# A change to a kernel

A Trainium2 kernel in raw Bass. Each change is traced through the code before it is run; then its result is given, and at the end why.

## The inputs

From the reference program:

~~~python
kernel_name = 'mk_sandwich_d1_jaxref_r4_96e569'
~~~

The reference program's inputs, by name, type and shape:

~~~text
L0_attn_hidden_states: float32 [16, 512, 512]
L0_attn_Wq: float32 [512, 512]
L0_attn_bq: float32 [512]
L0_attn_Wk: float32 [512, 512]
L0_attn_bk: float32 [512]
L0_attn_Wv: float32 [512, 512]
L0_attn_bv: float32 [512]
L0_attn_Wo: float32 [512, 512]
L0_attn_bo: float32 [512]
L0_ffn_gate_w: float32 [1408, 512]
L0_ffn_up_w: float32 [1408, 512]
L0_ffn_down_w: float32 [512, 1408]
L0_ffn_gate_s: float32 [1408]
L0_ffn_up_s: float32 [1408]
L0_ffn_down_s: float32 [512]
~~~

## The kernel

This version passes the check below. Parts that the changes do not touch are left out, as marked.

~~~python
from contextlib import ExitStack
import numpy as np
import concourse.bass as bass
from concourse import mybir
F32 = mybir.dt.float32
F16 = mybir.dt.float16
I32 = mybir.dt.int32
ALU = mybir.AluOpType
ACT = mybir.ActivationFunctionType
AX = mybir.AxisListType
RMAX = bass.bass_isa.ReduceOp.max
P = 128
NB, T, C = 16, 512, 512
H, DH = 32, 16
NT = T // P
NC = C // P
INTER = 1408
NI = INTER // P
EPS = 1e-5
EXPONENT_BITS = 0x7F800000
HG = 4
NG = H // HG
SLOT = 64
SHIFT_UNIT = 32768.0
NU = 2 * NT
def held(engine, value):
    return value if isinstance(value, int) else engine.to_reg(value)
def wait_if_any(engine, semaphore, value):
    if not isinstance(value, int) or value > 0:
        engine.wait_ge(semaphore, value)
def power_of_two_scales(dve, nc, link, largest_all, power, scale, unscale, reduced):
    dve.wait_ge(reduced, 1)
    link(nc.vector.tensor_scalar(power, largest_all, 2.0 ** -60, 2.0 ** 60, ALU.max, ALU.min))
    link(nc.vector.tensor_scalar(power.bitcast(I32), power.bitcast(I32), EXPONENT_BITS, None, ALU.bitwise_and))
    link(nc.vector.reciprocal(scale, power))
    link(nc.vector.tensor_scalar(scale, scale, 4.0, None, ALU.mult))
    link(nc.vector.tensor_scalar(unscale, power, 0.25, None, ALU.mult))
def attention_phase(nc, x, wT, bias, rope_cos, rope_sin, x1):
    ctx = ExitStack()
    with ctx:
        def sb(name, shape, dt=F32):
            return ctx.enter_context(nc.sbuf_tensor(name, shape, dt))
        def pb(name, shape, dt=F32):
            return ctx.enter_context(nc.psum_tensor(name, shape, dt))
        def sem(name):
            return ctx.enter_context(nc.semaphore(name))
        w_hi = sb("w_hi", [P, 4, NC, C], F16)
        w_lo = sb("w_lo", [P, 4, NC, C], F16)
        bias_sb = sb("bias_sb", [P, 4, C])
        cos_sb = sb("cos_sb", [P, NT, DH])
        sin_sb = sb("sin_sb", [P, NT, DH])
        ident = sb("ident", [P, P])
        ident16 = sb("ident16", [P, P], F16)
        causal = sb("causal", [P, T])
        neg_half = sb("neg_half", [P, NT])
        largest = sb("largest", [P, 8])
        largest_all = sb("largest_all", [P, 4])
        power = sb("power", [P, 4])
        scale = sb("scale", [P, 4])
        unscale = sb("unscale", [P, 4])
        exp_scale = sb("exp_scale", [P, 1])
        out_unscale = sb("out_unscale", [P, 1])
        xn = sb("xn", [P, NT, C])
        xr = sb("xr", [P, NT, C])
        xT_hi = sb("xT_hi", [P, NC, T], F16)
        xT_lo = sb("xT_lo", [P, NC, T], F16)
        aT_hi = sb("aT_hi", [P, NC, T], F16)
        aT_lo = sb("aT_lo", [P, NC, T], F16)
        qs = sb("qs", [P, NT, H, SLOT], F16)
        ks = sb("ks", [P, NT, H, SLOT], F16)
        vs = sb("vs", [P, NT, H, 32])
        biased = sb("biased", [P, 2, C])
        turned = sb("turned", [P, 2, C])
        roped = sb("roped", [P, 3, C])
        qT = sb("qT", [P, 2, 2, T], F16)
        qmT = sb("qmT", [P, 2, 2, T], F16)
        kTz = [sb(f"kTz{j}", [P, 3, 2, T], F16) for j in range(2)]
        probs = sb("probs", [P, NT, HG, T])
        row_max = sb("row_max", [P, 2, NT, HG])
        shift = sb("shift", [P, NT, HG])
        oT = sb("oT", [P, T])
        recip = sb("recip", [P, NT, HG])
        attn = sb("attn", [P, NT, C])
        stats = sb("stats", [P, NT, 6])
        mv = sb("mv", [P, NT, 2])
        var = sb("var", [P, NT])
        rstd = sb("rstd", [P, NT])
        stats1 = sb("stats1", [P, NT, 6])
        mv1 = sb("mv1", [P, NT, 2])
        var1 = sb("var1", [P, NT])
        rstd1 = sb("rstd1", [P, NT])
        ring = pb("ring", [P, 4, 512])
        narrow = pb("narrow", [P, 2, 512])
        av = pb("av", [P, T])
        turn = pb("turn", [P, T])
        turn16 = turn[:, :].bitcast(F16).rearrange("p (a t) -> p a t", a=2)
        weights_in = sem("weights_in")
        tables_in = sem("tables_in")
        consts = sem("consts")
        largest_ready = sem("largest_ready")
        largest_reduced = sem("largest_reduced")
        setup_step = sem("setup_step")
        setup_done = sem("setup_done")
        x_in = sem("x_in")
        xr_in = sem("xr_in")
        x1_out = sem("x1_out")
        var_ready = sem("var_ready")
        rstd_ready = sem("rstd_ready")
        ln1_step = sem("ln1_step")
        xn_ready = sem("xn_ready")
        narrow_full = sem("narrow_full")
        narrow_free = sem("narrow_free")
        xT_hi_done = sem("xT_hi_done")
        aT_hi_done = sem("aT_hi_done")
        k_and_q_biased = sem("k_and_q_biased")
        turned_done = sem("turned_done")
        roped_done = sem("roped_done")
        qk_hi = sem("qk_hi")
        qk_lo = sem("qk_lo")
        turn_full = sem("turn_full")
        turn_read_act = sem("turn_read_act")
        turn_read_dve = sem("turn_read_dve")
        shift_step = sem("shift_step")
        shift_ready = sem("shift_ready")
        v_full = sem("v_full")
        v_read = sem("v_read")
        st_full = sem("st_full")
        st_read = sem("st_read")
        masked = sem("masked")
        av_done = sem("av_done")
        oT_ready = sem("oT_ready")
        recip_done = sem("recip_done")
        out_full = sem("out_full")
        out_read = sem("out_read")
        out_step = sem("out_step")
        projected_normed = sem("projected_normed")
        var1_ready = sem("var1_ready")
        rstd1_ready = sem("rstd1_ready")
        x1_ready = sem("x1_ready")
        NS = NG * NU
        AHEAD = NU + 5
        START = -2 * NU
        FRONT = NC + 2 * NT
        FRONT_AT = NS - AHEAD
        FRONT_SLOTS = NS - FRONT_AT - 2
        N_NARROW = FRONT + 2 * NS
        V_AT = {START: [(0, c) for c in range(NC)]}
        V_AT |= {START + n - NC + 1: [divmod(n, NC)] for n in range(NC, NT * NC)}
        A_AT = {3 * NU + 2: 0, 5 * NU + 2: 1, 7 * NU + 2: 2}
        WEIGH_LAG = 6
        QT_OF_UNIT = (2, 2, 3, 3, 1, 1, 0, 0)
        def transposes_at(w):
            g, u = divmod(w, NU)
            out = []
            if w == START:
                out.append(("q", 0))
            if u == 1 and g + 2 < NG:
                out.append(("k", g + 2))
            if w in A_AT:
                out.append(("a", A_AT[w]))
            if u == 3 and g + 3 < NG:
                out.append(("q", g + 3))
            if u == 5 and 0 <= g + 1 < NG:
                out.append(("m", g + 1))
            if u == 7 and g >= 1:
                out.append(("o", g - 1))
            return out
        turn_uses = [use for w in range(START, NS) for use in transposes_at(w)] + [("o", NG - 1), ("a", NC - 1)]
        N_TURN = len(turn_uses)
        def read_by(kinds, use):
            return sum(kind in kinds for kind, _ in turn_uses[:use])
        BY_ACT, BY_DVE = read_by("qmk", N_TURN), read_by("koa", N_TURN)
        def weighed_at(w):
            n = (w - WEIGH_LAG) // 2
            return n if n >= 0 and w % 2 == 0 and n < NG * NT else None
        def unit_of_maximum(s):
            g, u = divmod(s, NU)
            return g, QT_OF_UNIT[u], u % 2
        block = ctx.enter_context(nc.Block())
        @block.sync
        def _(sp):
            for n in range(4):
                sp.dma_start(probs[:, n, :, :], wT[n]).then_inc(weights_in, 16)
            for n in range(4):
                sp.dma_start(bias_sb[:, n, :], bias[n]).then_inc(tables_in, 16)
            sp.dma_start(cos_sb[:, :, :], rope_cos).then_inc(tables_in, 16)
            sp.dma_start(sin_sb[:, :, :], rope_sin).then_inc(tables_in, 16)
            sp.dma_start(xn[:, :, :], x[0, :, :, :]).then_inc(x_in, 16)
            sp.dma_start(xr[:, :, :], x[0, :, :, :]).then_inc(xr_in, 16)
            def sequence(i, last):
                if not last:
                    sp.wait_ge(narrow_full, N_NARROW * i + NC)
                    sp.dma_start(xn[:, :, :], x[i + 1, :, :, :]).then_inc(x_in, 16)
                if not isinstance(i, int) or i > 0:
                    sp.wait_ge(x1_ready, i)
                    sp.dma_start(x1[i - 1, :, :, :], xr[:, :, :]).then_inc(x1_out, 16)
                    sp.wait_ge(x1_out, 16 * i)
                    sp.dma_start(xr[:, :, :], x[i, :, :, :]).then_inc(xr_in, 16)
            sequence(0, False)
            with sp.Fori(1, NB - 1) as i:
                sequence(i, False)
            sequence(NB - 1, True)
            sp.wait_ge(x1_ready, NB)
            sp.dma_start(x1[NB - 1, :, :, :], xr[:, :, :]).then_inc(x1_out, 16)
            sp.wait_ge(x1_out, 16 * NB)
        @block.gpsimd
        def _(pool):
            nc.gpsimd.memset(ident[:, :], 0.0).then_inc(consts, 1)
            nc.gpsimd.memset(ident16[:, :], 0.0).then_inc(consts, 1)
            nc.gpsimd.memset(causal[:, :], 0.0).then_inc(consts, 1)
            nc.gpsimd.memset(neg_half[:, :], -0.5).then_inc(consts, 1)
            pool.wait_ge(consts, 4)
            for m in (ident, ident16):
                nc.gpsimd.affine_select(out=m[:, :], in_=m[:, :], compare_op=ALU.not_equal, fill=1.0, base=0,
                                        pattern=[[-1, P]], channel_multiplier=1).then_inc(consts, 1)
            tri = causal[:, T - P:T]
            nc.gpsimd.affine_select(out=tri, in_=tri, compare_op=ALU.is_ge, fill=-1e38, base=0,
                                    pattern=[[-1, P]], channel_multiplier=1).then_inc(consts, 1)
            pool.wait_ge(largest_ready, 1)
            nc.gpsimd.partition_all_reduce(largest_all[:, :], largest[:, 0:4], P, RMAX).then_inc(largest_reduced, 1)
            def inverse_root(i, ready, v, out, done):
                pool.wait_ge(ready, i + 1)
                nc.gpsimd.tensor_tensor(out, v, neg_half[:, :], ALU.pow).then_inc(done, 1)
            def turn_pairs(i, n):
                t = n % NT
                pool.wait_ge(k_and_q_biased, 2 * NT * i + n + 1)
                a = biased[:, n % 2, :].rearrange("p (h d) -> p h d", h=H)
                o = turned[:, n % 2, :].rearrange("p (h d) -> p h d", h=H)
                s = sin_sb[:, t:t + 1, :]
                half = DH // 2
                nc.gpsimd.tensor_tensor(o[:, :, 0:half], a[:, :, half:DH],
                                        s[:, :, 0:half].broadcast_to([P, H, half]), ALU.mult)
                nc.gpsimd.tensor_tensor(o[:, :, half:DH], a[:, :, 0:half],
                                        s[:, :, half:DH].broadcast_to([P, H, half]), ALU.mult).then_inc(turned_done, 1)
            def mask(i, n):
                kt = n % NT
                exps_done = held(pool, NS * i + 2 * n + 2)
                pool.wait_ge(consts, 7)
                pool.wait_ge(st_read, exps_done)
                d = probs[:, kt, :, P * kt:P * kt + P]
                nc.gpsimd.affine_select(out=d, in_=d, compare_op=ALU.is_ge, fill=0.0, base=0,
                                        pattern=[[0, HG], [1, P]], channel_multiplier=-1).then_inc(masked, 1)
            def residual(i):
                pool.wait_ge(xr_in, 16 * (i + 1))
                for t in range(NT):
                    pool.wait_ge(projected_normed, NT * i + t + 1)
                    last = nc.gpsimd.tensor_tensor(xr[:, t, :], xr[:, t, :], attn[:, t, :], ALU.add)
                last.then_inc(x1_ready, 1)
            def sequence(i, last):
                if not isinstance(i, int) or i > 0:
                    inverse_root(i - 1, var1_ready, var1[:, :], rstd1[:, :], rstd1_ready)
                    residual(i - 1)
                for w in range(2, NS + 1):
                    if w % 2 == 0:
                        mask(i, w // 2 - 1)
                    if not last and w == FRONT_AT - 2:
                        inverse_root(i + 1, var_ready, var[:, :], rstd[:, :], rstd_ready)
                    n = w - FRONT_AT - NC - 1
                    if not last and 0 <= n < FRONT_SLOTS - NC:
                        turn_pairs(i + 1, n)
                if not last:
                    for n in range(FRONT_SLOTS - NC, 2 * NT):
                        turn_pairs(i + 1, n)
            inverse_root(0, var_ready, var[:, :], rstd[:, :], rstd_ready)
            for n in range(2 * NT):
                turn_pairs(0, n)
            sequence(0, False)
            with pool.Fori(1, NB - 1) as i:
                sequence(i, False)
            sequence(NB - 1, True)
            inverse_root(NB - 1, var1_ready, var1[:, :], rstd1[:, :], rstd1_ready)
            residual(NB - 1)
        @block.scalar
        def _(act):
            def high_of_x(i, c):
                act.wait_ge(narrow_full, N_NARROW * i + c + 1)
                nc.scalar.activation(xT_hi[:, c, :], narrow[:, c % 2, :], ACT.Copy).then_inc(xT_hi_done, 1)
            def high_of_k_or_q(i, n):
                t = n % NT
                act.wait_ge(roped_done, 2 * NT * i + n + 1)
                src = roped[:, n % 3, :].rearrange("p (h o d) -> p h o d", h=H, o=1).broadcast_to([P, H, 2, DH])
                dst = (ks if n < NT else qs)[:, t, :, :].rearrange("p h (s d) -> p h s d", d=DH)
                dst = dst[:, :, 0:2, :] if n < NT else dst[:, :, 0:3:2, :]
                nc.scalar.activation(dst, src, ACT.Copy).then_inc(qk_hi, 1)
            def front(i, f):
                if f < NC:
                    high_of_x(i, f)
                elif f >= NC + 2:
                    high_of_k_or_q(i, f - NC - 2)
            def high_of_attention(i, c):
                act.wait_ge(turn_full, N_TURN * i + turn_uses.index(("a", c)) + 1)
                nc.scalar.activation(aT_hi[:, c, :], turn[:, :], ACT.Copy).then_inc(aT_hi_done, 1)
            def read_transposed(i, kind, g):
                act.wait_ge(turn_full, N_TURN * i + turn_uses.index((kind, g)) + 1)
                if kind == "k":
                    dst, src = kTz[1][SLOT:P, g % 3, :, :], turn16[SLOT:P]
                else:
                    dst, src = (qT if kind == "q" else qmT)[:, g % 2, :, :], turn16
                nc.scalar.activation(dst, src, ACT.Copy).then_inc(turn_read_act, 1)
            def exponentials(i, w):
                g, u = divmod(w, NU)
                kt, pair = divmod(u, 2)
                if g > 0:
                    act.wait_ge(av_done, NG * NT * i + NT * (g - 1) + kt + 1)
                act.wait_ge(st_full, NS * i + w + 1)
                bank = 2 * (w % 2)
                nc.scalar.activation(probs[:, kt, 2 * pair:2 * pair + 2, P * kt:T], ring[:, bank:bank + 2, 0:T - P * kt],
                                     ACT.Exp, scale=exp_scale[:, 0:1]).then_inc(st_read, 1)
            def read_weighed(i, g):
                act.wait_ge(av_done, NG * NT * i + NT * (g + 1))
                nc.scalar.activation(oT[:, :], av[:, :], ACT.Copy).then_inc(oT_ready, 1)
            def sequence(i, last):
                for w in range(START, NS):
                    g, u = divmod(w, NU)
                    if u == 5 and g >= 1:
                        read_weighed(i, g - 1)
                    if w >= 0:
                        exponentials(i, w)
                    for kind, n in transposes_at(w):
                        if kind in "qmk":
                            read_transposed(i, kind, n)
                        elif kind == "a":
                            high_of_attention(i, n)
                    if not last and 0 <= w - FRONT_AT < FRONT_SLOTS:
                        front(i + 1, w - FRONT_AT)
                if not last:
                    front(i + 1, FRONT - 1)
                read_weighed(i, NG - 1)
                if not last:
                    front(i + 1, FRONT)
                high_of_attention(i, NC - 1)
                if not last:
                    front(i + 1, FRONT + 1)
            act.wait_ge(setup_done, 1)
            for f in range(FRONT + 2):
                front(0, f)
            with act.Fori(0, NB - 1) as i:
                sequence(i, False)
            sequence(NB - 1, True)
        @block.vector
        def _(dve):
            steps = [0]
            def setup(ins):
                steps[0] += 1
                ins.then_inc(setup_step, 1)
                dve.wait_ge(setup_step, steps[0])
            nc.vector.memset(qs[:, :, :, :], 0.0)
            nc.vector.memset(ks[:, :, :, :], 0.0)
            nc.vector.memset(vs[:, :, :, :], 0.0)
            nc.vector.memset(kTz[0][:, :, :, :], 0.0)
            setup(nc.vector.memset(kTz[1][:, :, :, :], 0.0))
            nc.vector.memset(ks[:, :, :, 3 * DH:3 * DH + 2], SHIFT_UNIT)
            setup(nc.vector.memset(vs[:, :, :, DH:DH + 1], 1.0))
            dve.wait_ge(weights_in, 64)
            dve.wait_ge(tables_in, 96)
            for n in range(4):
                nc.vector.tensor_reduce(largest[:, n:n + 1], probs[:, n, :, :], AX.XY, ALU.max,
                                        apply_absolute_value=True)
                last = nc.vector.tensor_reduce(largest[:, 4 + n:5 + n], bias_sb[:, n, :], AX.X, ALU.max,
                                               apply_absolute_value=True)
            setup(last)
            setup(nc.vector.tensor_scalar(largest[:, 4:8], largest[:, 4:8], 1.0 / C, None, ALU.mult))
            nc.vector.tensor_tensor(largest[:, 0:4], largest[:, 0:4], largest[:, 4:8], ALU.max).then_inc(largest_ready, 1)
            power_of_two_scales(dve, nc, setup, largest_all[:, :], power[:, :], scale[:, :],
                                unscale[:, :], largest_reduced)
            for n in range(3):
                nc.vector.tensor_scalar(bias_sb[:, n, :], bias_sb[:, n, :], scale[:, n:n + 1], None, ALU.mult)
            nc.vector.tensor_scalar(exp_scale[:, :], unscale[:, 0:1], unscale[:, 1:2], DH ** -0.5, ALU.mult, ALU.mult)
            nc.vector.tensor_scalar(out_unscale[:, :], unscale[:, 2:3], unscale[:, 3:4], None, ALU.mult)
            for n in range(4):
                last = nc.vector.tensor_scalar(w_hi[:, n, :, :], probs[:, n, :, :], scale[:, n:n + 1], None, ALU.mult)
            setup(last)
# ... lines 373 to 378 left out
            def await_step(step_semaphore, value, stats_next=False):
                done = held(dve, value)
                if stats_next:
                    dve.wait_ge(setup_done, 1)
                dve.wait_ge(step_semaphore, done)
            def statistics_of_x(i, t):
                arrived = held(dve, 16 * (i + 1))
                dve.wait_ge(setup_done, 1)
                dve.wait_ge(x_in, arrived)
                nc.vector.bn_stats(stats[:, t, :], xn[:, t, :]).then_inc(ln1_step, 1)
            def variance_of_x(i):
                await_step(ln1_step, (NT + 1) * i + NT, True)
                for t in range(NT):
                    last = nc.vector.bn_aggr(mv[:, t, :], stats[:, t, :])
                last.then_inc(ln1_step, 1)
            def shifted_variance_of_x(i):
                await_step(ln1_step, (NT + 1) * (i + 1))
                nc.vector.tensor_scalar(var[:, :], mv[:, :, 1], EPS, None, ALU.add).then_inc(var_ready, 1)
            def normalise_x(i):
                dve.wait_ge(rstd_ready, i + 1)
                for t in range(NT):
                    last = nc.vector.tensor_scalar(xn[:, t, :], xn[:, t, :], mv[:, t, 0:1], rstd[:, t:t + 1],
                                                   ALU.subtract, ALU.mult)
                last.then_inc(xn_ready, 1)
            def low_of_x(i, c):
                dve.wait_ge(xT_hi_done, NC * i + c + 1)
                nc.vector.tensor_tensor(xT_lo[:, c, :], narrow[:, c % 2, :], xT_hi[:, c, :],
                                        ALU.subtract).then_inc(narrow_free, 1)
            def low_of_attention(i, c):
                dve.wait_ge(aT_hi_done, NC * i + c + 1)
                nc.vector.tensor_tensor(aT_lo[:, c, :], turn[:, :], aT_hi[:, c, :],
                                        ALU.subtract).then_inc(turn_read_dve, 1)
            def bias_and_cosine(i, n):
                t, which = n % NT, 1 - n // NT
                wait_if_any(dve, turned_done, 2 * NT * i + n - 1)
                dve.wait_ge(narrow_full, N_NARROW * i + NC + n + 1)
                nc.vector.tensor_tensor(biased[:, n % 2, :], narrow[:, (NC + n) % 2, :], bias_sb[:, which, :],
                                        ALU.add).then_inc(narrow_free, 1)
                await_step(narrow_free, N_NARROW * i + NC + n + 1)
                r = roped[:, n % 3, :].rearrange("p (h d) -> p h d", h=H)
                nc.vector.tensor_tensor(r, biased[:, n % 2, :].rearrange("p (h d) -> p h d", h=H),
                                        cos_sb[:, t:t + 1, :].broadcast_to([P, H, DH]),
                                        ALU.mult).then_inc(k_and_q_biased, 1)
            def add_sine(i, n):
                dve.wait_ge(turned_done, 2 * NT * i + n + 1)
                nc.vector.tensor_tensor(roped[:, n % 3, :], roped[:, n % 3, :], turned[:, n % 2, :],
                                        ALU.add).then_inc(roped_done, 1)
            def low_of_k_or_q(i, n):
                t = n % NT
                dst, at = (ks, 2 * DH) if n < NT else (qs, DH)
                dve.wait_ge(qk_hi, 2 * NT * i + n + 1)
                nc.vector.tensor_tensor(dst[:, t, :, at:at + DH],
                                        roped[:, n % 3, :].rearrange("p (h d) -> p h d", h=H),
                                        dst[:, t, :, 0:DH], ALU.subtract).then_inc(qk_lo, 1)
            def front(i, f):
                n = f - NC
                if n < 0:
                    low_of_x(i, f)
                    return
                if n < 2 * NT:
                    bias_and_cosine(i, n)
                if n >= 2:
                    low_of_k_or_q(i, n - 2)
                if n == NT:
                    nc.vector.memset(qs[:, :, :, 3 * DH:3 * DH + 2], 0.0)
                if 1 <= n <= 2 * NT:
                    add_sine(i, n - 1)
            def bias_v(i, t):
                dve.wait_ge(v_full, NT * i + t + 1)
                nc.vector.tensor_tensor(vs[:, t, :, 0:DH], ring[:, t, :].rearrange("p (h d) -> p h d", h=H),
                                        bias_sb[:, 2, :].rearrange("p (h d) -> p h d", h=H),
                                        ALU.add).then_inc(v_read, 1)
            def read_k(i, g):
                dve.wait_ge(turn_full, N_TURN * i + turn_uses.index(("k", g)) + 1)
                nc.vector.tensor_copy(kTz[0][0:SLOT, g % 3, :, :], turn16[0:SLOT]).then_inc(turn_read_dve, 1)
            def maximum(i, s, j):
                g, qt, pair = unit_of_maximum(s)
                n = P * (qt + 1)
                filled = held(dve, N_NARROW * i + FRONT + 2 * s + j + 1)
                dve.wait_ge(consts, 7)
                dve.wait_ge(narrow_full, filled)
                nc.vector.tensor_tensor_reduce(
                    out=narrow[:, j, 0:n], in0=narrow[:, j, 0:n], in1=causal[:, T - n:T], scale=1.0,
                    scalar=-3e38, op0=ALU.add, op1=ALU.max,
                    accum_out=row_max[:, g % 2, qt, 2 * pair + j:2 * pair + j + 1]).then_inc(narrow_free, 1)
            def maxima_beside_q(i, g, part):
                m = qs[:, :, HG * g:HG * (g + 1), :]
                if part == 0:
                    await_step(narrow_free, N_NARROW * i + FRONT + 2 * NU * (g + 1))
                    nc.vector.tensor_scalar(shift[:, :, :], row_max[:, g % 2, :, :], -1.0 / SHIFT_UNIT, None,
                                            ALU.mult).then_inc(shift_step, 1)
                elif part == 1:
                    await_step(shift_step, 2 * NG * i + 2 * g + 1)
                    nc.vector.tensor_copy(m[:, :, :, 3 * DH], shift[:, :, :]).then_inc(shift_step, 1)
                else:
                    await_step(shift_step, 2 * NG * i + 2 * g + 2)
                    nc.vector.tensor_tensor(m[:, :, :, 3 * DH + 1], shift[:, :, :], m[:, :, :, 3 * DH],
                                            ALU.subtract).then_inc(shift_ready, 1)
            def reciprocal_of_sums(i, g):
                dve.wait_ge(turn_full, N_TURN * i + turn_uses.index(("o", g)) + 1)
                o = turn[:, :].rearrange("p (t h c) -> p t h c", t=NT, c=32)
                nc.vector.reciprocal(recip[:, :, :], o[:, :, :, DH]).then_inc(recip_done, 1)
            def divide_by_sums(i, g):
                await_step(recip_done, NG * i + g + 1)
                o = turn[:, :].rearrange("p (t h c) -> p t h c", t=NT, c=32)
                r = recip[:, :, :].rearrange("p t (h o) -> p t h o", o=1).broadcast_to([P, NT, HG, DH])
                dst = attn[:, :, HG * DH * g:HG * DH * (g + 1)].rearrange("p t (h d) -> p t h d", h=HG)
                nc.vector.tensor_tensor(dst, o[:, :, :, 0:DH], r, ALU.mult).then_inc(turn_read_dve, 1)
            def bias_of_projected(i, t):
                dve.wait_ge(out_full, NT * i + t + 1)
                nc.vector.scalar_tensor_tensor(attn[:, t, :], ring[:, t, :], out_unscale[:, 0:1],
                                               bias_sb[:, 3, :], ALU.mult, ALU.add).then_inc(out_read, 1)
            def statistics_of_projected(i, t):
                await_step(out_read, NT * i + t + 1, True)
                nc.vector.bn_stats(stats1[:, t, :], attn[:, t, :]).then_inc(out_step, 1)
            def variance_of_projected(i):
                await_step(out_step, (NT + 1) * i + NT, True)
                for t in range(NT):
                    last = nc.vector.bn_aggr(mv1[:, t, :], stats1[:, t, :])
                last.then_inc(out_step, 1)
            def shifted_variance_of_projected(i):
                await_step(out_step, (NT + 1) * (i + 1))
                nc.vector.tensor_scalar(var1[:, :], mv1[:, :, 1], EPS, None, ALU.add).then_inc(var1_ready, 1)
            def normalise_projected(i, t):
                if t == 0:
                    dve.wait_ge(rstd1_ready, i + 1)
                nc.vector.tensor_scalar(attn[:, t, :], attn[:, t, :], mv1[:, t, 0:1], rstd1[:, t:t + 1],
                                        ALU.subtract, ALU.mult).then_inc(projected_normed, 1)
            def end_of_projection(i, step):
                if 0 <= step < NT:
                    statistics_of_projected(i, step)
                elif step == NT:
                    variance_of_projected(i)
                elif step == NT + 1:
                    shifted_variance_of_projected(i)
                elif NT + 3 <= step < 2 * NT + 3:
                    normalise_projected(i, step - NT - 3)
            def sequence(i, last):
                for w in range(START, NS):
                    g, u = divmod(w, NU)
                    s = w + AHEAD
                    if 0 <= s < NS:
                        maximum(i, s, 0)
                    if s % NU == 0 and 0 < s <= NS:
                        maxima_beside_q(i, s // NU - 1, 0)
                    if s % NU == 1 and 1 < s <= NS + 1:
                        maxima_beside_q(i, s // NU - 1, 2)
                    if u == 0 and g >= 2:
                        reciprocal_of_sums(i, g - 2)
                    for t, c in V_AT.get(w - 1, []):
                        if c == NC - 1:
                            bias_v(i, t)
                    if 0 <= s < NS:
                        maximum(i, s, 1)
                    if s % NU == 0 and 0 < s <= NS:
                        maxima_beside_q(i, s // NU - 1, 1)
                    if u == 0 and g >= 2:
                        divide_by_sums(i, g - 2)
                    for kind, n in transposes_at(w):
                        if kind == "k":
                            read_k(i, n)
                        elif kind == "a":
                            low_of_attention(i, n)
                    if not isinstance(i, int) or i > 0:
                        end_of_projection(i - 1, w + NT)
                    if not last:
                        f = w - FRONT_AT
                        if -8 <= f < -4:
                            statistics_of_x(i + 1, f + 8)
                        if f == -4:
                            variance_of_x(i + 1)
                        if f == -3:
                            shifted_variance_of_x(i + 1)
                        if f == -1:
                            normalise_x(i + 1)
                        if 0 <= f < FRONT_SLOTS:
                            front(i + 1, f)
                reciprocal_of_sums(i, NG - 2)
                divide_by_sums(i, NG - 2)
                if not last:
                    front(i + 1, FRONT - 1)
                reciprocal_of_sums(i, NG - 1)
                divide_by_sums(i, NG - 1)
                if not last:
                    front(i + 1, FRONT)
                low_of_attention(i, NC - 1)
                if not last:
                    front(i + 1, FRONT + 1)
                for t in range(NT):
                    bias_of_projected(i, t)
            for t in range(NT):
                statistics_of_x(0, t)
            variance_of_x(0)
            shifted_variance_of_x(0)
            normalise_x(0)
            for f in range(FRONT + 2):
                front(0, f)
            sequence(0, False)
            with dve.Fori(1, NB - 1) as i:
                sequence(i, False)
            sequence(NB - 1, True)
            for step in range(2 * NT + 3):
                end_of_projection(NB - 1, step)
        @block.tensor
        def _(pe):
            def three_products(out, a_hi, a_lo, b_hi, b_lo, first, last):
                nc.tensor.matmul(out, a_hi, b_hi, start=first, stop=False)
                nc.tensor.matmul(out, a_hi, b_lo, start=False, stop=False)
                return nc.tensor.matmul(out, a_lo, b_hi, start=False, stop=last)
            def project(out, hi, lo, w, t, channel_tiles):
                for c in channel_tiles:
                    last = three_products(out, hi[:, c, P * t:P * (t + 1)], lo[:, c, P * t:P * (t + 1)],
                                          w_hi[:, w, c, :], w_lo[:, w, c, :], c == 0, c == NC - 1)
                return last
# ... lines 593 to 606 left out
            def transposed(i, kind, n):
                use = turn_uses.index((kind, n))
                if use == 0:
                    wait_if_any(pe, turn_read_dve, BY_DVE * i)
# ... lines 611 to 630 left out
                else:
                    pe.wait_ge(turn_read_dve,
                               BY_DVE * i + read_by("koa", turn_uses.index(("o", 2 * n + 1)) + 1))
                    for t in range(NT):
                        last = nc.tensor.transpose(turn[:, P * t:P * (t + 1)], attn[:, t, P * n:P * (n + 1)], ident[:, :])
                last.then_inc(turn_full, 1)
            def score(i, s, j):
                g, qt, pair = unit_of_maximum(s)
                if s % NU == 0 and j == 0:
                    placed = max(turn_uses.index(("q", g)), turn_uses.index(("k", g))) + 1
                    pe.wait_ge(turn_read_act, BY_ACT * i + read_by("qmk", placed))
                    pe.wait_ge(turn_read_dve, BY_DVE * i + read_by("koa", turn_uses.index(("k", g)) + 1))
                wait_if_any(pe, narrow_free, N_NARROW * i + FRONT + 2 * s + j - 1)
                nc.tensor.matmul(narrow[:, j, 0:P * (qt + 1)], qT[:, g % 2, pair, P * qt:P * (qt + 1)],
                                 kTz[j][:, g % 3, pair, 0:P * (qt + 1)], start=True, stop=True).then_inc(narrow_full, 1)
            def score_transposed(i, w):
                g, u = divmod(w, NU)
                kt, pair = divmod(u, 2)
                if u == 0:
                    pe.wait_ge(turn_read_act, BY_ACT * i + read_by("qmk", turn_uses.index(("m", g)) + 1))
                if w < 2:
                    pe.wait_ge(v_read, NT * i + 2 * w + 2)
# ... lines 653 to 659 left out
            def weigh(i, n):
                g, kt = divmod(n, NT)
                pe.wait_ge(masked, NG * NT * i + n + 1)
                if n == 0:
                    pe.wait_ge(v_read, NT * (i + 1))
                if kt == 0:
                    wait_if_any(pe, oT_ready, NG * i + g)
                for j in range(HG):
                    last = nc.tensor.matmul(av[32 * j:32 * j + 32, P * kt:T], vs[:, kt, HG * g + j, :],
                                            probs[:, kt, j, P * kt:T], start=kt == 0, stop=kt == NT - 1,
                                            tile_position=(0, 32 * j), skip_group_check=True)
                last.then_inc(av_done, 1)
            def sequence(i, last):
                for w in range(START, NS):
                    s = w + AHEAD
                    if 0 <= s < NS:
                        score(i, s, 0)
                    if w >= 0:
                        score_transposed(i, w)
                    if 0 <= s < NS:
                        score(i, s, 1)
                    if weighed_at(w) is not None:
                        weigh(i, weighed_at(w))
                    for kind, n in transposes_at(w):
                        transposed(i, kind, n)
                    for t, c in V_AT.get(w, []):
                        if c == 0:
                            wait_if_any(pe, out_read, NT * (i - 1) + t + 1)
                        done = project(ring[:, t, :], xT_hi, xT_lo, 2, t, (c,))
                        if c == NC - 1:
                            done.then_inc(v_full, 1)
                    if not last and 0 <= w - FRONT_AT < FRONT_SLOTS:
                        front(i + 1, w - FRONT_AT)
                def project_out(tokens, channel_tiles):
                    for t in tokens:
                        last = project(ring[:, t, :], aT_hi, aT_lo, 3, t, channel_tiles)
                        if NC - 1 in channel_tiles:
                            last.then_inc(out_full, 1)
                early = range(NC - 1)
                weigh(i, NG * NT - 3)
                if not last:
                    front(i + 1, FRONT - 1)
                weigh(i, NG * NT - 2)
                weigh(i, NG * NT - 1)
                pe.wait_ge(st_read, NS * (i + 1))
                pe.wait_ge(turn_read_dve, BY_DVE * i + read_by("koa", turn_uses.index(("a", NC - 2)) + 1))
                project_out((0, 1), early)
                transposed(i, "o", NG - 1)
                project_out((2,), early)
                transposed(i, "a", NC - 1)
                project_out((3,), early)
                pe.wait_ge(turn_read_dve, BY_DVE * (i + 1))
                project_out(range(NT), range(NC - 1, NC))
# ... lines 713 to 720 left out
def ffn_phase(nc, x1, gateT, upT, downT, gate_s, up_s, down_s, out):
    ctx = ExitStack()
    with ctx:
        def sb(name, shape, dt=F32):
            return ctx.enter_context(nc.sbuf_tensor(name, shape, dt))
        def pb(name, shape, dt=F32):
            return ctx.enter_context(nc.psum_tensor(name, shape, dt))
        def sem(name):
            return ctx.enter_context(nc.semaphore(name))
# ... lines 730 to 750 left out
        xn = sb("f_xn", [P, NT, C])
        xr = sb("f_xr", [P, NT, C])
        xT_hi = sb("f_xT_hi", [P, NC, T], F16)
        xT_lo = sb("f_xT_lo", [P, NC, T], F16)
# ... lines 755 to 776 left out
        x_in = sem("f_x_in")
        xr_in = sem("f_xr_in")
        out_done = sem("out_done")
        var_ready = sem("f_var_ready")
# ... lines 781 to 800 left out
        def _(sp):
            for r, w in zip(raw, (gateT, upT, downT)):
                sp.dma_start(r[:, :, :], w).then_inc(weights_in, 16)
            sp.dma_start(scales[:, 0, :], gate_s).then_inc(tables_in, 16)
            sp.dma_start(scales[:, 1, :], up_s).then_inc(tables_in, 16)
            sp.dma_start(down_row[:, :], down_s).then_inc(tables_in, 16)
            sp.dma_start(xn[:, :, :], x1[0, :, :, :]).then_inc(x_in, 16)
            def sequence(i, last):
                wait_if_any(sp, out_ready, i)
                if not isinstance(i, int) or i > 0:
                    sp.dma_start(out[i - 1, :, :, :], xr[:, :, :]).then_inc(out_done, 16)
                wait_if_any(sp, out_done, 16 * i)
                sp.dma_start(xr[:, :, :], x1[i, :, :, :]).then_inc(xr_in, 16)
                if not last:
                    sp.wait_ge(xT_full, NC * (i + 1))
                    sp.dma_start(xn[:, :, :], x1[i + 1, :, :, :]).then_inc(x_in, 16)
            sequence(0, False)
            with sp.Fori(1, NB - 1) as i:
                sequence(i, False)
            sequence(NB - 1, True)
            sp.wait_ge(out_ready, NB)
            sp.dma_start(out[NB - 1, :, :, :], xr[:, :, :]).then_inc(out_done, 16)
            sp.wait_ge(out_done, 16 * NB)
        @block.gpsimd
        def _(pool):
            nc.gpsimd.memset(ident[:, :], 0.0).then_inc(consts, 1)
            nc.gpsimd.memset(neg_half[:, :], -0.5).then_inc(consts, 1)
            pool.wait_ge(consts, 2)
            nc.gpsimd.affine_select(out=ident[:, :], in_=ident[:, :], compare_op=ALU.not_equal, fill=1.0, base=0,
                                    pattern=[[-1, P]], channel_multiplier=1).then_inc(consts, 1)
            pool.wait_ge(largest_ready, 1)
            nc.gpsimd.partition_all_reduce(largest_all[:, 0:5], largest[:, 0:5], P, RMAX).then_inc(largest_reduced, 1)
            pool.wait_ge(largest_ready, 2)
            nc.gpsimd.partition_all_reduce(rest_all[:, :], rest[:, 0:1], P, RMAX).then_inc(largest_reduced, 1)
            def inverse_root(i, ready, v, out, done):
                pool.wait_ge(ready, i + 1)
                nc.gpsimd.tensor_tensor(out, v, neg_half[:, :], ALU.pow).then_inc(done, 1)
            inverse_root(0, var_ready, var[:, :], rstd[:, :], rstd_ready)
            inverse_root(1, var_ready, var[:, :], rstd[:, :], rstd_ready)
            with pool.Fori(1, NB - 1) as i:
                inverse_root(i - 1, var1_ready, var1[:, :], rstd1[:, :], rstd1_ready)
                inverse_root(i + 1, var_ready, var[:, :], rstd[:, :], rstd_ready)
            for i in (NB - 2, NB - 1):
                inverse_root(i, var1_ready, var1[:, :], rstd1[:, :], rstd1_ready)
        @block.scalar
        def _(act):
            def sequence(i):
                for c in range(NC):
                    act.wait_ge(xT_full, NC * i + c + 1)
                    nc.scalar.activation(xT_hi[:, c, :], gu[:, c, :], ACT.Copy).then_inc(hiT_done, 1)
                def gate(b):
                    act.wait_ge(gate_full, NI * i + b + 1)
                    wait_if_any(act, hidden_done, NI * i + b - 1)
                    nc.scalar.activation(silu[:, b % 2, :], gu[:, 2 * (b % 2), :], ACT.Silu,
                                         scale=gate_scale[:, b:b + 1]).then_inc(silu_done, 1)
                gate(0)
                for b in range(NI):
                    if b + 1 < NI:
                        gate(b + 1)
                    wait_if_any(act, down_step, NI * i + b - 2)
                    act.wait_ge(hidden_done, NI * i + b + 1)
                    nc.scalar.activation(hid_hi[:, b % 3, :], hidden[:, b % 2, :], ACT.Copy).then_inc(hid_hi_done, 1)
            act.wait_ge(setup_done, 1)
            sequence(0)
            with act.Fori(1, NB) as i:
                sequence(i)
        @block.vector
        def _(dve):
            steps = [0]
            def setup(ins):
                steps[0] += 1
                ins.then_inc(setup_step, 1)
                dve.wait_ge(setup_step, steps[0])
# ... lines 874 to 911 left out
            def ln2(k):
                def step(ins, stats_next=False):
                    step.n += 1
                    ins.then_inc(ln_step, 1)
                    done = held(dve, 2 * k + step.n)
                    if stats_next:
                        dve.wait_ge(setup_done, 1)
                    dve.wait_ge(ln_step, done)
# ... lines 920 to 926 left out
                step(last)
                nc.vector.tensor_scalar(var[:, :], mv[:, :, 1], EPS, None, ALU.add).then_inc(var_ready, 1)
                dve.wait_ge(rstd_ready, k + 1)
                for t in range(NT):
# ... lines 931 to 933 left out
            def finish(i):
                def step(ins, stats_next=False):
                    step.n += 1
                    ins.then_inc(end_step, 1)
                    done = held(dve, 3 * i + step.n)
                    if stats_next:
                        dve.wait_ge(setup_done, 1)
                    dve.wait_ge(end_step, done)
# ... lines 942 to 951 left out
                step(last)
                nc.vector.tensor_scalar(var1[:, :], mv1[:, :, 1], EPS, None, ALU.add).then_inc(var1_ready, 1)
                dve.wait_ge(rstd1_ready, i + 1)
                for t in range(NT):
                    last = nc.vector.tensor_scalar(y[:, t, :], y[:, t, :], mv1[:, t, 0:1], rstd1[:, t:t + 1],
                                                   ALU.subtract, ALU.mult)
                step(last)
                dve.wait_ge(xr_in, 16 * i + 16)
                nc.vector.tensor_tensor(xr[:, :, :], xr[:, :, :], y[:, :, :], ALU.add).then_inc(out_ready, 1)
            def sequence(i, last_sequence):
                for c in range(NC):
                    dve.wait_ge(hiT_done, NC * i + c + 1)
                    nc.vector.tensor_tensor(xT_lo[:, c, :], gu[:, c, :], xT_hi[:, c, :], ALU.subtract).then_inc(loT_done, 1)
                def product(b):
                    wait_if_any(dve, hid_hi_done, NI * i + b - 1)
                    wait_if_any(dve, hid_lo_done, NI * i + b - 1)
                    dve.wait_ge(up_full, NI * i + b + 1)
                    dve.wait_ge(silu_done, NI * i + b + 1)
                    nc.vector.scalar_tensor_tensor(hidden[:, b % 2, :], gu[:, 2 * (b % 2) + 1, :], up_scale[:, b:b + 1],
                                                   silu[:, b % 2, :], ALU.mult, ALU.mult).then_inc(hidden_done, 1)
                if not isinstance(i, int) or i > 0:
                    finish(i - 1)
                product(0)
                for b in range(NI):
                    if b + 1 < NI:
                        product(b + 1)
                    wait_if_any(dve, down_step, NI * i + b - 2)
                    dve.wait_ge(hid_hi_done, NI * i + b + 1)
                    nc.vector.tensor_tensor(hid_lo[:, b % 3, :], hidden[:, b % 2, :], hid_hi[:, b % 3, :],
                                            ALU.subtract).then_inc(hid_lo_done, 1)
                    if b == 4 and not last_sequence:
                        ln2(i + 1)
            ln2(0)
# ... lines 985 to 990 left out
        def _(pe):
            def sequence(i, with_rest):
                pe.wait_ge(xn_ready, i + 1)
                wait_if_any(pe, hidden_done, NI * i)
                for c in range(NC):
                    for t in range(NT):
                        last = nc.tensor.transpose(gu[:, c, P * t:P * (t + 1)], xn[:, t, P * c:P * (c + 1)], ident[:, :])
                    last.then_inc(xT_full, 1)
                def inner(hi, lo, b, bank):
                    cols = slice(P * b, P * (b + 1))
                    for c in range(NC):
                        nc.tensor.matmul(gu[:, bank, :], hi[:, c, cols], xT_hi[:, c, :], start=c == 0, stop=False)
                        end = c == NC - 1
                        last = nc.tensor.matmul(gu[:, bank, :], hi[:, c, cols], xT_lo[:, c, :], start=False,
                                                stop=end and not with_rest)
                        if with_rest:
                            last = nc.tensor.matmul(gu[:, bank, :], lo[:, c, cols], xT_hi[:, c, :], start=False, stop=end)
                    return last
                def project_down(b):
                    pe.wait_ge(hid_lo_done, NI * i + b + 1)
                    if b == 0:
                        wait_if_any(pe, down_read, NT * i)
                    for t in range(NT):
                        rows = slice(P * t, P * (t + 1))
                        nc.tensor.matmul(down[:, t, :], hid_hi[:, b % 3, rows], down_hi[:, b, :], start=b == 0, stop=False)
                        if with_rest:
                            nc.tensor.matmul(down[:, t, :], hid_hi[:, b % 3, rows], down_lo[:, b, :], start=False,
                                             stop=False)
                        last = nc.tensor.matmul(down[:, t, :], hid_lo[:, b % 3, rows], down_hi[:, b, :], start=False,
                                                stop=b == NI - 1)
                    last.then_inc(down_step, 1)
                pe.wait_ge(loT_done, NC * (i + 1))
                for b in range(NI):
                    wait_if_any(pe, hidden_done, NI * i + b - 1)
                    inner(gate_hi, gate_lo, b, 2 * (b % 2)).then_inc(gate_full, 1)
                    inner(up_hi, up_lo, b, 2 * (b % 2) + 1).then_inc(up_full, 1)
                    if b >= 2:
                        project_down(b - 2)
                project_down(NI - 2)
                project_down(NI - 1)
            pe.wait_ge(setup_done, 1)
            pe.wait_ge(consts, 3)
            any_rest = pe.alloc_register("any_rest")
            pe.reg_load(any_rest, has_rest[0:1, 0:1].bitcast(I32))
            with pe.If_ne(any_rest, 0):
                sequence(0, True)
                with pe.Fori(1, NB) as i:
                    sequence(i, True)
            with pe.Else():
                sequence(0, False)
                with pe.Fori(1, NB) as i:
                    sequence(i, False)
def rope_tables():
    frame, gamma = 144, 0.5
    theta = (np.float32(10000.0) ** (-np.arange(0, DH, 2, dtype=np.float32) / np.float32(DH))).astype(np.float32)
    tok = np.arange(T)
    temporal = np.floor((tok // frame).astype(np.float32) * gamma).astype(np.int32)
    angle = (tok.astype(np.float32)[:, None] * theta).astype(np.float64)
    angle += (temporal.astype(np.float32)[:, None] * theta).astype(np.float64)
    cos = np.concatenate([np.cos(angle), np.cos(angle)], 1).astype(np.float32)
    sin = np.concatenate([-np.sin(angle), np.sin(angle)], 1).astype(np.float32)
    return [np.ascontiguousarray(a.reshape(NT, P, DH).transpose(1, 0, 2)) for a in (cos, sin)]
def by_partition(a, tiles):
    return np.ascontiguousarray(a.reshape(tiles, P, -1).transpose(1, 0, 2))
def kernel(**inputs):
# ... lines 1056 to 1070 left out
    ap = {n: nc.dram_tensor(n, a.shape, mybir.dt.from_np(a.dtype), kind="ExternalInput").ap() for n, a in arrays.items()}
    x1 = nc.dram_tensor("x1", (NB, P, NT, C), F32, kind="Internal").ap()
    out = nc.dram_tensor("out", (NB, P, NT, C), F32, kind="ExternalOutput").ap()
# ... lines 1074 to 1079 left out
~~~

## The check

Each version is built for the chip and then run in the instruction-level simulator with its race detector on. The run must end, and the outputs must be finite and agree with the reference within bounds. A version can fail by a data race, a semaphore race, a deadlock, NaN or inf, wrong values, a read of memory that it has not written, or a refusal by the build. The simulator fills memory that was never written with NaN and refuses most reads of bytes that still belong to an earlier tile.

## Change 1, to the kernel above

~~~diff
--- before.py
+++ after.py
@@ -146,6 +146,7 @@
         N_NARROW = FRONT + 2 * NS
         V_AT = {START: [(0, c) for c in range(NC)]}
         V_AT |= {START + n - NC + 1: [divmod(n, NC)] for n in range(NC, NT * NC)}
+        RESIDUAL_AT = (5, 7, 9, 11)
         A_AT = {3 * NU + 2: 0, 5 * NU + 2: 1, 7 * NU + 2: 2}
         WEIGH_LAG = 6
         QT_OF_UNIT = (2, 2, 3, 3, 1, 1, 0, 0)
@@ -240,17 +241,19 @@
                 d = probs[:, kt, :, P * kt:P * kt + P]
                 nc.gpsimd.affine_select(out=d, in_=d, compare_op=ALU.is_ge, fill=0.0, base=0,
                                         pattern=[[0, HG], [1, P]], channel_multiplier=-1).then_inc(masked, 1)
-            def residual(i):
-                pool.wait_ge(xr_in, 16 * (i + 1))
-                for t in range(NT):
-                    pool.wait_ge(projected_normed, NT * i + t + 1)
-                    last = nc.gpsimd.tensor_tensor(xr[:, t, :], xr[:, t, :], attn[:, t, :], ALU.add)
-                last.then_inc(x1_ready, 1)
+            def residual(i, t):
+                if t == 0:
+                    pool.wait_ge(xr_in, 16 * (i + 1))
+                pool.wait_ge(projected_normed, NT * i + t + 1)
+                added = nc.gpsimd.tensor_tensor(xr[:, t, :], xr[:, t, :], attn[:, t, :], ALU.add)
+                if t == NT - 1:
+                    added.then_inc(x1_ready, 1)
             def sequence(i, last):
                 if not isinstance(i, int) or i > 0:
                     inverse_root(i - 1, var1_ready, var1[:, :], rstd1[:, :], rstd1_ready)
-                    residual(i - 1)
                 for w in range(2, NS + 1):
+                    if (not isinstance(i, int) or i > 0) and w in RESIDUAL_AT:
+                        residual(i - 1, RESIDUAL_AT.index(w))
                     if w % 2 == 0:
                         mask(i, w // 2 - 1)
                     if not last and w == FRONT_AT - 2:
@@ -269,7 +272,8 @@
                 sequence(i, False)
             sequence(NB - 1, True)
             inverse_root(NB - 1, var1_ready, var1[:, :], rstd1[:, :], rstd1_ready)
-            residual(NB - 1)
+            for t in range(NT):
+                residual(NB - 1, t)
         @block.scalar
         def _(act):
             def high_of_x(i, c):
@@ -479,6 +483,8 @@
                 o = turn[:, :].rearrange("p (t h c) -> p t h c", t=NT, c=32)
                 nc.vector.reciprocal(recip[:, :, :], o[:, :, :, DH]).then_inc(recip_done, 1)
             def divide_by_sums(i, g):
+                if g == 0:
+                    wait_if_any(dve, x1_ready, i)
                 await_step(recip_done, NG * i + g + 1)
                 o = turn[:, :].rearrange("p (t h c) -> p t h c", t=NT, c=32)
                 r = recip[:, :, :].rearrange("p t (h o) -> p t h o", o=1).broadcast_to([P, NT, HG, DH])
~~~

### Trace

1. Hunks in order.
   - `RESIDUAL_AT = (5, 7, 9, 11)`: a Python tuple, no memory.
   - Pool `residual` now takes `(i, t)`. It reads `attn[:, t, :]`, updates `xr[:, t, :]`, waits on `xr_in` only for t=0 and on `projected_normed` every time, and increments `x1_ready` only for t=3.
   - Pool `sequence`: the four adds move from before the loop to w=5, 7, 9, 11, among the `mask` calls.
   - Pool tail: a loop over t for NB-1.
   - DVE `divide_by_sums`: for g=0, a new `wait_if_any(dve, x1_ready, i)`.

2. Constants. NT=4, NC=4, NG=8, NU=8, NS=64, AHEAD=13, START=-16, FRONT=12, FRONT_AT=51, FRONT_SLOTS=11. The Pool loop covers w=2..64, so all four residual slots are met once per sequence. `RESIDUAL_AT.index(w)` gives t=0..3.

3. Counts. Does `x1_ready` still step once per sequence? Sequence 0 is an int with i=0, so it makes no residual. The Fori runs i=1..14 and adds residual(0)..residual(13). Sequence 15 adds residual(14), and the tail adds residual(15). The total is 16, which matches SP's final `sp.wait_ge(x1_ready, NB)`. During sequence i the count reaches i, after the t=3 add of i-1. The DVE wait for i is skipped at i=0, is 1 at i=1, 8 at i=8 and 15 at i=15. Each value is produced by that same sequence's w=11 slot.

4. The removed order. Formerly residual(i-1) stood before mask(i,0), so `masked` → `weigh` → `av_done` → `oT_ready` → the "o" transpose → `turn_full` carried "attn has been read" to `divide_by_sums(i, 0)`. Now mask(i,0) at w=2 precedes every add. mask n needed for group 0 is n=0..3, at Pool w=2, 4, 6, 8. The adds for t=2 (w=9) and t=3 (w=11) follow mask 3, so the old chain no longer covers them. Can the divide overwrite `attn[:, :, 0:64]` while Pool reads it? The added wait on `x1_ready >= i` comes before that write in the DVE stream.

5. Does the one increment on t=3 cover the adds for t=0..2? Each covers all 128 partitions. The Trainium skill's GPSIMD page says that core k serves its own 16 partitions of every instruction and starts N+1 once it finishes its share of N. Completion requires all eight cores with writes drained. So completion of the t=3 add follows every core's earlier shares, including the masks between. The adds touch disjoint t slices, and partition by partition, so no core reads what another core wrote.

6. Other writers of `attn` in sequence i before the add. `normalise_projected(i-1, t)` runs at step 7+t, so at DVE w=3, 4, 5, 6, and increments `projected_normed`; Pool waits for 4(i-1)+t+1. `end_of_projection` statistics only read attn. The first divide is g-2=0 at DVE w=16. Groups 1 and up write from w=24 on, later on the same DVE stream behind the satisfied wait. `bias_of_projected(i, t)` comes at the end. No writer of attn lies ahead of the wait.

7. `xr`. residual(i-1, 0) waits `xr_in` for 16i. For i=1 that is the initial load; for i=2 it is the load in SP sequence 1, issued after the store's `x1_out` wait. t=1..3 follow in the Pool stream after that wait. SP's store waits `x1_ready` i, after the t=3 add. The reload waits `x1_out` 16i. Ordered as before.

8. Deadlock at the new DVE wait: DVE w=16 needs Pool w=11. Pool before w=11 runs masks n=0..4, the last needing `st_read` 64i+10, so ACT through w=9. ACT w=8 and w=9 are group 1, kt=0, and need `av_done` of weigh 0, which PE issues at w=6 after mask 0. Scores at PE w≤9 reach s=22, whose `narrow_free` needs come from DVE w≤9. The printed wait for "m" group 1 concerns a transpose placed at w=5, fed by `shift_ready` from DVE at s=17, w=4. DVE has run w≤15 by the time it blocks. Nothing printed at w≤9 or 10 needs a DVE item at w=16. Parts of `score_transposed` and `transposed` are left out and are not relied on beyond this.

9. Deadlock at the new Pool waits: the w=5 slot needs `projected_normed` from DVE w=3. That needs `rstd1_ready`, which Pool still produces before its loop, from `var1_ready` at DVE w=1 (step 5). DVE w=3 needs narrow scores at s=16, from PE w=3. PE's first `masked` wait is at w=6, for mask 0 (Pool w=2). Slots 7, 9, 11 need DVE w=4, 5, 6, whose scores s=17..19 stand on PE before weigh 0 in w=6 (both scores precede `weigh` in the body). mask 2 sits behind slot 5 and is needed at PE w=10; mask 3 behind slot 7, needed at w=12. All lags are positive.

10. SP: sequence i issues the `xn` load for i+1 before its `x1_ready` wait. So `statistics_of_x(i+1)` at DVE w=43 is not held by the later residual. By then `x1_ready` has risen too, since Pool passed w=11.

11. Other data that leaned on the old Pool position: `var1` and `rstd1`. Pool writes `rstd1` for i only in the next sequence, after `var1_ready`, which DVE raises after its normalise reads of i-1. `causal`, `ident` and `probs` are guarded by `consts`, `st_read` and `masked`, untouched. The x1 DRAM store is also unchanged.

12. Semaphore use and legality. `x1_ready` has one incrementing engine and now two waiting ones, SP and DVE, with no clear in the printed code. DVE waiting on the raw loop value has the form SP already uses on this same semaphore. Pool operands stay fp32 in SBUF with the same shapes. At i=0, `wait_if_any` with an int 0 emits nothing, and nothing of an earlier sequence exists to protect.

13. Weighing. No fault was found. The riskiest access is the DVE write of attn group 0 at w=16 against Pool's reads at w=9 and 11, which lost its old ordering. The line `wait_if_any(dve, x1_ready, i)` closes it with the right count, and Pool reaches its increment without needing DVE past w=15. Arithmetic is unchanged. The forecast is a pass.

Verdict before the run: it passes the check (chance of passing: 91 in 100).

### Result

The version passed the check.

## Why change 1 passed

A near version failed with a data race:

~~~text
RaceCondition: Single-core race (core 0)
WRITE(attn) without proper synchronization with prior op READ(attn) which is Pool instruction #91, but this WRITE is only synchronized with Pool instructions through #90.
Prior Instruction I-330 :  PL TensorTensor wait:S[projected_normed]>=R[Pool_tmp_327] out=[dt.float32@xr_set+1536:[[2048, 128], [1, 512]]] in=[dt.float32@xr_set+1536:[[2048, 128], [1, 512]], dt.float32@attn_set+1536:[[2048, 128], [1, 512]]] op=AluOpType.add  update:S[x1_ready]++1
[cut]
~~~

From that version to this one:

~~~diff
--- before.py
+++ after.py
@@ -484,4 +484,6 @@
                 nc.vector.reciprocal(recip[:, :, :], o[:, :, :, DH]).then_inc(recip_done, 1)
             def divide_by_sums(i, g):
+                if g == 0:
+                    wait_if_any(dve, x1_ready, i)
                 await_step(recip_done, NG * i + g + 1)
                 o = turn[:, :].rearrange("p (t h c) -> p t h c", t=NT, c=32)
~~~

The place most likely to break was DVE's write of `attn` group 0 in `divide_by_sums(i, 0)` at w=16, while Pool may still be reading `attn` in the residual of sequence i-1.

With `RESIDUAL_AT = (5, 7, 9, 11)`, the indirect chain runs through `masked`. Mask 4 is issued at Pool w=10, PE waits for it in `weigh(i, 4)` at w=14, and the "o" 0 transpose follows at w=15. DVE waits for that transpose in `reciprocal_of_sums`. This chain covers the adds at w=5, 7 and 9, but not t=3 at w=11.

The near version's message fits. The unsynchronised read is Pool #91, an add at `attn_set+1536`, which is 3·512 and so t=3, and it increments `x1_ready`. Cover ends at #90, likely mask 4. The writer is cut off and is likely the group 0 divide.

The only differing lines are `if g == 0:` and `wait_if_any(dve, x1_ready, i)`. The t=3 add of i-1 raises `x1_ready` to i, so DVE cannot write before it completes. Groups 1 to 7 follow on the same DVE stream. Pool reaches w=11 without DVE's w=16, so the wait closes no cycle.

The deciding rule, from the code and the message: inside one Block, a write on one engine needs a wait that covers another engine's last read of those bytes.

On a chip. No chip run of this version is shown, and a pass in the simulator leaves that open.

The trace in hindsight. The forecast was right, and steps 4 and 8 decided it.

Step 4 is false in part: "The adds for t=2 (w=9) and t=3 (w=11) follow mask 3, so the old chain no longer covers them". PE also waits for mask 4 in `weigh(i, 4)` at w=14, before the w=15 transpose, and mask 4 follows the w=9 add. Only t=3 was uncovered, as cover through #90 with #91 open agrees. Step 13 repeats it with "Pool's reads at w=9 and 11"; only w=11 had lost its order. Step 6 ends with "No writer of attn lies ahead of the wait", which its own list contradicts: `normalise_projected(i-1, t)` writes `attn` at DVE w=3 to 6, ahead of the wait. Those writes are safe because Pool's add of each t waits for that t's `projected_normed`.

The counts in steps 3 and 9 recount correctly. Step 8 touched the partly printed `score_transposed` and `transposed`; the pass settles in the simulator its doubt about a deadlock.

To carry over. When reads on one engine are spread among instructions whose semaphore used to order a later overwrite, find the last such instruction the writer's chain waits for; if any read is issued after it, the overwrite must also wait for the completion of the last such read.
